# A change to a kernel

A Trainium2 kernel in Tile for eight cores. Each change is traced through the code before it is run; then its result is given, and at the end why.

## The inputs

From the reference program:

~~~python
kernel_name = 'mk_decoder_postln_d1_seqx_r4_22f595'
~~~

The reference program's inputs, by name, type and shape, before any split over the cores:

~~~text
x: bfloat16 [8, 256, 256]
ctx_768: bfloat16 [8, 77, 192]
L0_attn_W_qkv: bfloat16 [256, 768]
L0_attn_W_out: bfloat16 [256, 256]
L0_xattn_Wq: bfloat16 [256, 256]
L0_xattn_bq: bfloat16 [256]
L0_xattn_Wk: bfloat16 [192, 256]
L0_xattn_bk: bfloat16 [256]
L0_xattn_Wv: bfloat16 [192, 256]
L0_xattn_bv: bfloat16 [256]
L0_ffn_expert_sel: bfloat16 [32, 256]
L0_ffn_keys: bfloat16 [32, 256, 128]
L0_ffn_values: bfloat16 [32, 128, 256]
~~~

## The kernel

This version passes the check below.

~~~python
import concourse.bass as bass
import concourse.tile as tile
from concourse import mybir
from concourse.libnrt import PhysicalAddress, get_dma_mask_from_physical, logical_to_physical_core_id
BF = mybir.dt.bfloat16
F32 = mybir.dt.float32
I32 = mybir.dt.int32
AF = mybir.ActivationFunctionType
OP = mybir.AluOpType
AX = mybir.AxisListType
ET = mybir.EngineType
CORES = ("core_a", "core_b", "hbm")
NEG = -1e30
EPS = 1e-5
def input_shard_spec():
    return {"x": (CORES, None, None), "ctx_768": (CORES, None, None)}
def kernel(tc, ins, outs):
    nc = tc.nc
    PE, V, S, G = nc.tensor, nc.vector, nc.scalar, nc.gpsimd
    with (
        tc.sbuf_pool(name="const", bufs=1) as const,
        tc.sbuf_pool(name="work", bufs=3) as work,
        tc.sbuf_pool(name="small", bufs=6) as small,
        tc.psum_pool(name="big", bufs=4) as big,
        tc.psum_pool(name="misc", bufs=2) as misc,
        tc.psum_pool(name="accp", bufs=2) as accp,
        tc.tile_pool(name="dram", bufs=1, space=bass.MemoryType.DRAM) as dram,
    ):
        x_sb = const.tile([128, 2, 256], BF, name="x_sb")
        for t in range(2):
            nc.sync.dma_start(out=x_sb[:, t], in_=ins["x"][0, 128 * t:128 * t + 128, :])
        wq_in = ins["L0_attn_W_qkv"].rearrange("(c p) n -> p c n", p=128)
        wqkv = []
        for i in range(3):
            wqkv.append(const.tile([128, 2, 256], BF, name=f"wqkv{i}"))
        nc.scalar.dma_start(out=wqkv[1][:], in_=wq_in[:, :, 256:512])
        nc.sync.dma_start(out=wqkv[0][:], in_=wq_in[:, :, 0:256])
        nc.sync.dma_start(out=wqkv[2][:], in_=wq_in[:, :, 512:768])
        wout = const.tile([128, 2, 256], BF, name="wout")
        nc.sync.dma_start(out=wout[:], in_=ins["L0_attn_W_out"].rearrange("(c p) n -> p c n", p=128))
        ctx = const.tile([77, 192], BF, name="ctx")
        nc.sync.dma_start(out=ctx[:], in_=ins["ctx_768"][0])
        xwq = const.tile([128, 2, 256], BF, name="xwq")
        nc.sync.dma_start(out=xwq[:], in_=ins["L0_xattn_Wq"].rearrange("(c p) n -> p c n", p=128))
        xwk = const.tile([96, 2, 256], BF, name="xwk")
        nc.sync.dma_start(out=xwk[:], in_=ins["L0_xattn_Wk"].rearrange("(c p) n -> p c n", p=96))
        xwv = const.tile([97, 2, 256], BF, name="xwv")
        nc.sync.dma_start(out=xwv[0:96], in_=ins["L0_xattn_Wv"].rearrange("(c p) n -> p c n", p=96))
        nc.sync.dma_start(out=xwv[96:97, 0, :], in_=ins["L0_xattn_bv"].rearrange("(o n) -> o n", o=1))
        bk = const.tile([128, 2], BF, name="bk")
        nc.sync.dma_start(out=bk[:], in_=ins["L0_xattn_bk"].rearrange("(c p) -> p c", p=128))
        bq = const.tile([128, 2], BF, name="bq")
        nc.sync.dma_start(out=bq[:], in_=ins["L0_xattn_bq"].rearrange("(c p) -> p c", p=128))
        sel = const.tile([32, 256], BF, name="sel")
        nc.sync.dma_start(out=sel[:], in_=ins["L0_ffn_expert_sel"][:, :])
        keys = []
        vals = []
        for q in range(4):
            kt = const.tile([128, 8, 2, 128], BF, name=f"keys{q}")
            nc.sync.dma_start(out=kt[:], in_=ins["L0_ffn_keys"][8 * q:8 * q + 8].rearrange("e (p c) f -> p e c f", c=2))
            keys.append(kt)
        for q in range(4):
            vt = const.tile([128, 8, 256], BF, name=f"vals{q}")
            nc.sync.dma_start(out=vt[:], in_=ins["L0_ffn_values"][8 * q:8 * q + 8].rearrange("e f v -> f e v"))
            vals.append(vt)
        S.preload_act_table_set("natural_log_exp_and_others")
        warm = const.tile([128, 512], BF, name="warm")
        V.memset(warm[:], 0.0)
        ident = const.tile([128, 128], BF, name="ident")
        G.memset(ident[:], 0.0)
        G.affine_select(out=ident[:], in_=ident[:], pattern=[[-1, 128]], compare_op=OP.not_equal, fill=1.0, base=0, channel_multiplier=1)
        pidx = const.tile([128, 1], I32, name="pidx")
        G.iota(pidx[:], pattern=[[0, 1]], base=0, channel_multiplier=1)
        mask1 = const.tile([128, 128], BF, name="mask1")
        G.memset(mask1[:], 0.0)
        for h in range(2):
            m = mask1[64 * h:64 * h + 64, :]
            G.affine_select(out=m, in_=m, pattern=[[1, 128]], compare_op=OP.is_gt, fill=NEG, base=0, channel_multiplier=-1)
            G.affine_select(out=m, in_=m, pattern=[[-1, 128]], compare_op=OP.is_ge, fill=NEG, base=64, channel_multiplier=1)
        mask0 = const.tile([128, 128], BF, name="mask0")
        G.tensor_copy(mask0[:], mask1[:])
        G.memset(mask0[:, 0:64], NEG)
        nsel = const.tile([128, 4], BF, name="nsel")
        G.memset(nsel[:], 0.0)
        for g in range(4):
            n = nsel[32 * g:32 * g + 32]
            G.affine_select(out=n, in_=n, pattern=[[-1, 4]], compare_op=OP.not_equal, fill=-1.0, base=0, channel_multiplier=1)
        cen = const.tile([128, 2, 256], BF, name="cen")
        G.memset(cen[:], -1.0 / 256)
        for k in range(2):
            G.affine_select(out=cen[:, k, :], in_=cen[:, k, :], pattern=[[-1, 256]], compare_op=OP.not_equal, fill=255.0 / 256, base=128 * k, channel_multiplier=1)
        gath = const.tile([128, 2, 7, 256], BF, name="gath")
        mbufs = {}
        for t in range(2):
            for pr in range(2):
                mb = const.tile([128, 4, 32], BF, name=f"mbuf{t}{pr}")
                V.memset(mb[:], 0.0)
                mbufs[t, pr] = mb
        pbit = const.tile([128, 1], I32, name="pbit")
        hm = const.tile([128, 2], F32, name="hm")
        eps = const.tile([128, 1], F32, name="eps")
        V.memset(eps[:], EPS)
        logits = []
        for t in range(2):
            lg = const.tile([128, 36], F32, name=f"logits{t}")
            for i in range(4):
                G.memset(lg[:, 32 + i:33 + i], 2.0 ** (124 + i))
            logits.append(lg)
        xT = const.tile([128, 2, 320], BF, name="xT")
        V.memset(xT[:, :, 0:64], 0.0)
        qT, qz = [], []
        kz = const.tile([128, 2, 2, 320], BF, name="kz")
        kT = const.tile([128, 2, 320], BF, name="kT")
        for t in range(2):
            qT.append(const.tile([128, 2, 128], BF, name=f"qT{t}"))
            qz.append(const.tile([128, 2, 2, 128], BF, name=f"qz{t}"))
        V.memset(kz[:, :, :, 0:64], 0.0)
        V.memset(kT[:, :, 0:64], 0.0)
        V4 = const.tile([128, 4, 16, 17], BF, name="V4")
        V.memset(V4[:, :, :, 16:17], 1.0)
        cT = const.tile([97, 2, 77], BF, name="cT")
        V.memset(cT[96:97, :, :], 1.0)
        with tc.manual_schedule(engines={ET.PE, ET.DVE, ET.Activation, ET.Pool}):
            def warmup(n):
                w = big.tile([128, 256], F32, name="ps_b")
                for _ in range(n):
                    PE.matmul(w[:], lhsT=warm[:, 0:128], rhs=warm[:, 0:256], start=True, stop=True)
            def dummy(ap, n, start=False):
                for _ in range(n):
                    PE.matmul(ap, lhsT=warm[:, 0:128], rhs=warm[:, 0:256], start=start, stop=False, skip_group_check=True)
            V.tensor_single_scalar(out=pbit[:], in_=pidx[:], scalar=16, op=OP.bitwise_and)
            V.tensor_scalar(out=hm[:, 0:1], in0=pbit[:], scalar1=-1.0 / 16, scalar2=1.0, op0=OP.mult, op1=OP.add)
            V.tensor_scalar(out=hm[:, 1:2], in0=pbit[:], scalar1=1.0 / 16, scalar2=None, op0=OP.mult)
            warmup(8)
            px = [misc.tile([128, 2, 128], BF, name="ps_m") for t in range(2)]
            def x_tr(t):
                for c in range(2):
                    PE.transpose(px[t][:, c, :], x_sb[:, t, 128 * c:128 * c + 128], ident[:])
            x_tr(0)
            V.tensor_copy(xT[:, :, 64:192], px[0][:])
            warmup(2)
            def k_mm(j):
                if j == 0:
                    pk = [big.tile([128, 128], F32, name="ps_b") for m in range(2)]
                    dst = [p[:] for p in pk]
                else:
                    pk = accp.tile([128, 2, 128], F32, name="acc")
                    dst = [pk[:, m, :] for m in range(2)]
                for m in range(2):
                    for c in range(2):
                        PE.matmul(dst[m], lhsT=wqkv[1][:, c, 128 * m:128 * m + 128], rhs=xT[:, c, 64 + 128 * j:192 + 128 * j], start=c == 0, stop=c == 1)
                return pk
            def q_mm(j):
                pq = misc.tile([128, 2, 128], F32, name="ps_m")
                for m in range(2):
                    for c in range(2):
                        PE.matmul(pq[:, m, :], lhsT=wqkv[0][:, c, 128 * m:128 * m + 128], rhs=xT[:, c, 64 + 128 * j:192 + 128 * j], start=c == 0, stop=c == 1)
                return pq
            wo = const.tile([128, 2, 256], BF, name="wo")
            def center_wout():
                wsum = small.tile([128, 2], F32, name="wsum")
                junk = work.tile([128, 256], BF, name="junkw")
                for k in range(2):
                    S.activation(junk[:], wout[:, k, :], AF.Copy, scale=1.0 / 256, accum_out=wsum[:, k:k + 1])
                return wsum
            def center_wout2(wsum):
                for k in range(2):
                    G.tensor_scalar(out=wo[:, k, :], in0=wout[:, k, :], scalar1=wsum[:, k:k + 1], scalar2=None, op0=OP.subtract)
            def q_evac(j, pq):
                S.activation(qT[j][:], pq[:], AF.Copy)
            def kz_evac0(pk):
                for c in range(2):
                    V.tensor_tensor(out=kz[:, c, :, 64:192], in0=pk[c][:].unsqueeze(1).broadcast_to([128, 2, 128]), in1=hm[:].unsqueeze(2).broadcast_to([128, 2, 128]), op=OP.mult)
            def kz_evac1():
                for hp in range(2):
                    G.tensor_scalar(out=kz[:, :, hp, 192:320], in0=kT[:, :, 192:320], scalar1=hm[:, hp:hp + 1], scalar2=None, op0=OP.mult)
            def kT_evac0(pk):
                for c in range(2):
                    S.activation(kT[:, c, 64:192], pk[c][:], AF.Copy)
            def kT_evac1(pk):
                S.activation(kT[:, :, 192:320], pk[:], AF.Copy)
            def qz_evac(j, eng):
                for hp in range(2):
                    eng.tensor_scalar(out=qz[j][:, :, hp, :], in0=qT[j][:], scalar1=hm[:, hp:hp + 1], scalar2=None, op0=OP.mult)
            def v_mm(w):
                psv = accp.tile([128, 2, 256], F32, name="acc")
                for bb in range(2):
                    b = 2 * w + bb
                    for c in range(2):
                        PE.matmul(psv[:, bb, :], lhsT=xT[:, c, 64 * b:64 * b + 128], rhs=wqkv[2][:, c, :], start=c == 0, stop=c == 1)
                return psv
            def v_evac(w, psv):
                src = psv[:].rearrange("p b (h d) -> p b h d", d=16)
                for bb in range(2):
                    S.activation(V4[:, 2 * w + bb, :, 0:16], src[:, bb], AF.Copy)
            def v_evac2(w, psv):
                V.tensor_copy(V4[:, 2 * w:2 * w + 2, :, 0:16], psv[:].rearrange("p b (h d) -> p b h d", d=16))
            def s_stage(j, pr, pool=big, name="ps_b"):
                gs = (pr, pr + 2)
                ps = {g: pool.tile([128, 4, 128], F32, name=name) for g in gs}
                for par in range(2):
                    msk = mask0 if j == 0 and par == 0 else mask1
                    for g in gs:
                        r = slice(64 * (g // 2), 64 * (g // 2) + 64)
                        PE.matmul(ps[g][64 * par:64 * par + 64], lhsT=ident[r, r], rhs=msk[r].unsqueeze(1).broadcast_to([64, 4, 128]), start=True, stop=False, skip_group_check=True)
                for c in range(2):
                    for par in range(2):
                        for g in gs:
                            r = slice(32 * g, 32 * g + 32)
                            qs = 64 * par
                            PE.matmul(ps[g][64 * par:64 * par + 64, 2 * c:2 * c + 2, :], lhsT=qT[j][r, c, qs:qs + 64], rhs=kz[r, c, :, 128 * j + qs:128 * j + qs + 128], start=False, stop=True, skip_group_check=True)
                return ps
            def max_stage(j, ps, g):
                V.reduce_max(out=mbufs[j, g % 2][:, g, 0:4], in_=ps[g][:], axis=AX.X)
            def tr_pe(j, pr, n=0):
                pm = misc.tile([128, 128], BF, name="ps_m")
                for _ in range(n):
                    PE.transpose(pm[:], warm[:, 0:128], ident[:])
                PE.transpose(pm[:], mbufs[j, pr][:].rearrange("p g i -> p (g i)"), ident[:])
                return pm
            def tr_evac(pm):
                mT = work.tile([128, 128], BF, name="mT")
                V.tensor_copy(mT[:], pm[:])
                return mT
            def t_pre(j, pr):
                gs = (pr, pr + 2)
                ps = {g: big.tile([128, 4, 2, 64], F32, name="ps_b") for g in gs}
                for par in range(2):
                    msk = mask0 if j == 0 and par == 0 else mask1
                    for g in gs:
                        r = slice(64 * (g // 2), 64 * (g // 2) + 64)
                        PE.matmul(ps[g][:, :, par, :], lhsT=msk[r, :], rhs=ident[r, r].unsqueeze(1).broadcast_to([64, 4, 64]), start=par == 0, stop=False, skip_group_check=True)
                for c in range(2):
                    for par in range(2):
                        for g in gs:
                            r = slice(32 * g, 32 * g + 32)
                            qs = 64 * par
                            PE.matmul(ps[g][:, 2 * c:2 * c + 2, par, :], lhsT=kT[r, c, 128 * j + qs:128 * j + qs + 128], rhs=qz[j][r, c, :, qs:qs + 64], start=False, stop=False, skip_group_check=True)
                return ps
            def t_m(ps, pr, mT):
                gs = (pr, pr + 2)
                for i in range(4):
                    for g in gs:
                        r = slice(32 * g, 32 * g + 32)
                        PE.matmul(ps[g][:, i, :, :].rearrange("p a q -> p (a q)"), lhsT=nsel[r, i:i + 1].broadcast_to([32, 128]), rhs=mT[r, :], start=False, stop=True, skip_group_check=True)
            def exp_stage(ps, g):
                p = work.tile([128, 4, 2, 64], BF, name="p", bufs=4)
                S.activation(p[:], ps[g][:], AF.Exp, scale=0.25)
                return p
            def av_stage(j, po, g, p):
                for i in range(4):
                    h = 8 * (i // 2) + 2 * g + i % 2
                    for par in range(2):
                        PE.matmul(po[64 * par:64 * par + 64, h, :], lhsT=p[:, i, par, :], rhs=V4[:, 2 * j + par, h, :], start=True, stop=True)
            def xset1():
                pcs = misc.tile([128, 4, 78], BF, name="ps_m")
                for c in range(2):
                    PE.transpose(pcs[0:96, c, 0:77], ctx[:, 96 * c:96 * c + 96], ident[0:77, 0:77])
                for c in range(2):
                    PE.transpose(pcs[:, 2 + c, 0:32], sel[:, c::2], ident[0:32, 0:32])
                S.activation(cT[0:96], pcs[0:96, 0:2, 0:77], AF.Copy)
                selT = const.tile([128, 2, 64], BF, name="selT")
                S.activation(selT[:, :, 0:32], pcs[:, 2:4, 0:32], AF.Copy, scale=-1.0)
                S.activation(selT[:, :, 32:64], pcs[:, 2:4, 0:32], AF.Copy)
                pw = accp.tile([128, 2, 2, 128], BF, name="acc")
                for hc in range(2):
                    for dc in range(2):
                        PE.transpose(pw[:, hc, dc, :], xwq[:, dc, 128 * hc:128 * hc + 128], ident[:])
                return pw, selT
            def xset1_evac(pw):
                wqT = const.tile([128, 2, 256], BF, name="wqT")
                V.tensor_copy(wqT[:], pw[:].rearrange("p h d n -> p h (d n)"))
                return wqT
            def xset2k():
                pk = misc.tile([128, 2, 77], F32, name="ps_m")
                for m in range(2):
                    for c in range(2):
                        PE.matmul(pk[:, m, :], lhsT=xwk[:, c, 128 * m:128 * m + 128], rhs=cT[0:96, c, :], start=c == 0, stop=c == 1)
                return pk
            def xset2k_evac(pk):
                kcT = const.tile([128, 2, 77], BF, name="kcT")
                for m in range(2):
                    S.activation(kcT[:, m, :], pk[:, m, :], AF.Identity, bias=bk[:, m:m + 1])
                return kcT
            def xset2v():
                pv = accp.tile([77, 256], F32, name="acc")
                PE.matmul(pv[:], lhsT=cT[0:97, 0, :], rhs=xwv[0:97, 0, :], start=True, stop=False)
                PE.matmul(pv[:], lhsT=cT[0:96, 1, :], rhs=xwv[0:96, 1, :], start=False, stop=True)
                pvs = work.tile([77, 256], BF, name="pvs")
                vsum = small.tile([77, 1], F32, name="vsum")
                S.activation(pvs[:], pv[:], AF.Copy, accum_out=vsum[:])
                vmean = small.tile([77, 1], F32, name="vmean")
                G.tensor_scalar(out=vmean[:], in0=vsum[:], scalar1=1.0 / 256, scalar2=None, op0=OP.mult)
                vc = const.tile([77, 256], BF, name="vc")
                G.tensor_scalar(out=vc[:], in0=pvs[:], scalar1=vmean[:], scalar2=None, op0=OP.subtract)
                return vc
            def xset3(wqT, kcT):
                pa = misc.tile([128, 3, 77], F32, name="ps_m")
                for c in range(2):
                    for hc in range(2):
                        PE.matmul(pa[:, c, :], lhsT=wqT[:, hc, c::2], rhs=kcT[:, hc, :], start=hc == 0, stop=hc == 1)
                for hc in range(2):
                    PE.matmul(pa[:, 2, :], lhsT=bq[:, hc:hc + 1].broadcast_to([128, 128]), rhs=kcT[:, hc, :], start=hc == 0, stop=hc == 1)
                A = const.tile([128, 2, 77], BF, name="A")
                S.activation(A[:], pa[:, 0:2, :], AF.Copy, scale=1.0 / 16)
                c0 = const.tile([128, 77], F32, name="c0")
                S.activation(c0[:], pa[:, 2, :], AF.Copy, scale=1.0 / 16)
                return A, c0
            class Tok:
                pass
            def norm_stage(j, po):
                rd = small.tile([128, 16], F32, name="rd")
                V.reciprocal(rd[:].unsqueeze(2), po[:, :, 16:17])
                o = work.tile([128, 256], BF, name="o")
                V.tensor_tensor(out=o[:].rearrange("p (h d) -> p h d", d=16), in0=po[:, :, 0:16], in1=rd[:].unsqueeze(2).broadcast_to([128, 16, 16]), op=OP.mult)
                return o
            def proj_stage(j, o):
                pt = misc.tile([128, 2, 128], BF, name="ps_m")
                for c in range(2):
                    PE.transpose(pt[:, c, :], o[:, 128 * c:128 * c + 128], ident[:])
                oT = work.tile([128, 2, 128], BF, name="oT")
                V.tensor_copy(oT[:], pt[:])
                return oT
            def resid_mm(j):
                k_ = Tok()
                acc = accp.tile([128, 512], F32, name="acc")
                k_.T = acc[:, 0:256].rearrange("p (c n) -> p c n", c=2)
                k_.tok = acc[:, 256:512]
                xs = slice(64 + 128 * j, 192 + 128 * j)
                for k in range(2):
                    PE.matmul(k_.tok, lhsT=xT[:, k, xs], rhs=cen[:, k, :], start=k == 0, stop=False, skip_group_check=True)
                for c in range(2):
                    for k in range(2):
                        PE.matmul(k_.T[:, c, :], lhsT=cen[:, k, c::2], rhs=xT[:, k, xs], start=False, stop=False, skip_group_check=True)
                return k_
            def proj_mm(j, k_, oT):
                for k in range(2):
                    PE.matmul(k_.tok, lhsT=oT[:, k, :], rhs=wo[:, k, :], start=False, stop=False, skip_group_check=True)
                for c in range(2):
                    for k in range(2):
                        PE.matmul(k_.T[:, c, :], lhsT=wo[:, k, c::2], rhs=oT[:, k, :], start=False, stop=False, skip_group_check=True)
            def stat1(k_, mid=lambda: None):
                junk = work.tile([128, 256], BF, name="junk")
                ss = small.tile([128, 1], F32, name="ss")
                S.activation(junk[:], k_.tok, AF.Square, accum_out=ss[:])
                k_.r1T = work.tile([128, 2, 128], BF, name="r1T")
                S.activation(k_.r1T[:], k_.T, AF.Copy)
                lnv = small.tile([128, 1], F32, name="lnv")
                S.activation(lnv[:], ss[:], AF.Ln, scale=1.0 / 256, bias=eps[:])
                k_.rs1 = small.tile([128, 1], F32, name="rs1")
                S.activation(k_.rs1[:], lnv[:], AF.Exp, scale=-0.5)
                k_.sg1 = small.tile([128, 1], F32, name="sg1")
                S.activation(k_.sg1[:], lnv[:], AF.Exp, scale=0.5)
                k_.mid = mid()
                k_.e2 = small.tile([128, 1], F32, name="e2")
                k_.ss1 = ss
            def score_pe(k_, n=0):
                ps = misc.tile([128, 256], F32, name="ps_m")
                dummy(ps[:], n, True)
                ps = ps[:, 0:77]
                for c in range(2):
                    PE.matmul(ps, lhsT=k_.r1T[:, c, :], rhs=A[:, c, :], start=c == 0, stop=c == 1)
                return ps
            def score_soft(k_, ps, mid=lambda: None):
                s = work.tile([128, 77], F32, name="s2")
                V.scalar_tensor_tensor(out=s[:], in0=ps, scalar=k_.rs1[:], in1=c0[:], op0=OP.mult, op1=OP.add)
                mid()
                nm = small.tile([128, 1], F32, name="nm")
                V.reduce_max(out=nm[:], in_=s[:], axis=AX.X, negate=True)
                return s, nm
            def score_exp(s, nm):
                p = work.tile([128, 77], BF, name="p2")
                den = small.tile([128, 1], F32, name="den")
                S.activation(p[:], s[:], AF.Exp, bias=nm[:], accum_out=den[:])
                return p, den
            def score_norm(k_, p, den, mid=lambda: None):
                rd = small.tile([128, 1], F32, name="rd2")
                V.reciprocal(rd[:], den[:])
                k_.mid = mid()
                pn = work.tile([128, 77], BF, name="pn")
                V.tensor_scalar(out=pn[:], in0=p[:], scalar1=rd[:], scalar2=k_.sg1[:], op0=OP.mult, op1=OP.mult)
                V.tensor_scalar(out=k_.e2[:], in0=k_.ss1[:], scalar1=EPS / 256, scalar2=EPS * EPS, op0=OP.mult, op1=OP.add)
                return pn
            def xav_stage(k_, pn, n=0, fill=lambda: None):
                pt = misc.tile([77, 128], BF, name="ps_m")
                for _ in range(n):
                    PE.transpose(pt[:], warm[:, 0:77], ident[:])
                PE.transpose(pt[:], pn[:], ident[:])
                pts = work.tile([77, 128], BF, name="pts2")
                V.tensor_copy(pts[:], pt[:])
                res = fill()
                for c in range(2):
                    PE.matmul(k_.T[:, c, :], lhsT=vc[:, c::2], rhs=pts[:], start=False, stop=True, skip_group_check=True)
                k_.r2T = work.tile([128, 2, 128], BF, name="r2T")
                for c in range(2):
                    V.tensor_copy(k_.r2T[:, c, :], k_.T[:, c, :])
                k_.pts = pts
                return res
            def tok_mm(k_):
                PE.matmul(k_.tok, lhsT=k_.pts[:], rhs=vc[:], start=False, stop=False, skip_group_check=True)
            def stat2(k_):
                junk = work.tile([128, 256], BF, name="junk")
                ss = small.tile([128, 1], F32, name="ss")
                S.activation(junk[:], k_.tok, AF.Square, accum_out=ss[:])
                lnv = small.tile([128, 1], F32, name="lnv")
                S.activation(lnv[:], ss[:], AF.Ln, scale=1.0 / 256, bias=k_.e2[:])
                k_.rs2 = small.tile([128, 1], F32, name="rs2")
                S.activation(k_.rs2[:], lnv[:], AF.Exp, scale=-0.5)
                k_.ss2 = ss
            def eps3(k_):
                k_.e3 = small.tile([128, 1], F32, name="e3")
                V.scalar_tensor_tensor(out=k_.e3[:], in0=k_.ss2[:], scalar=1.0 / 256, in1=k_.e2[:], op0=OP.mult, op1=OP.add)
                V.tensor_scalar(out=k_.e3[:], in0=k_.e3[:], scalar1=EPS, scalar2=None, op0=OP.mult)
            def router_bank(n):
                ps = misc.tile([128, 256], F32, name="ps_m")
                dummy(ps[:], n, True)
                return ps
            def router_pe(k_, ps):
                for c in range(2):
                    PE.matmul(ps[:, 0:64], lhsT=k_.r2T[:, c, :], rhs=selT[:, c, :], start=c == 0, stop=c == 1)
            def router_stage(t, k_, ps):
                ez = small.tile([128, 32], F32, name="ez")
                S.activation(ez[:], ps[:, 0:32], AF.Exp, scale=k_.rs2[:])
                return ez
            def topk(t, ps):
                lg = logits[t]
                V.tensor_copy(lg[:, 0:32], ps[:, 32:64])
                top = small.tile([128, 8], F32, name="top")
                V.max(top[:], lg[:])
                rep = small.tile([128, 36], F32, name="rep")
                V.match_replace(out=rep[:], in_to_replace=top[:], in_values=lg[:], imm_value=-(2.0 ** 127))
                mk = small.tile([128, 32], F32, name="mk")
                V.tensor_single_scalar(out=mk[:], in_=rep[:, 0:32], scalar=-(2.0 ** 127), op=OP.is_equal)
                return mk
            def gates(ez, mk, mid=lambda f: f()):
                ez1 = small.tile([128, 32], F32, name="ez1")
                res = mid(lambda: V.tensor_scalar_add(ez1[:], ez[:], 1.0))
                gt = small.tile([128, 32], F32, name="gt")
                V.reciprocal(gt[:], ez1[:])
                gf = work.tile([128, 32], BF, name="gf")
                V.tensor_tensor(out=gf[:], in0=gt[:], in1=mk[:], op=OP.mult)
                return gf, res
            def gate_write(t, gf):
                pt = misc.tile([32, 128], BF, name="ps_m")
                PE.transpose(pt[:], gf[:], ident[:])
                gT = work.tile([32, 128], BF, name="gT")
                V.tensor_copy(gT[:], pt[:])
                gd = dram.tile([32, 128], BF, name=f"gd{t}")
                nc.sync.dma_start(out=gd[:], in_=gT[:])
                return gd
            def gate_tile(t):
                return const.tile([128, 32, 128], BF, name=f"gb{t}")
            def gate_read(gb, gd, a, b):
                nc.sync.dma_start(out=gb[:, a:b], in_=gd[a:b, :].unsqueeze(0).broadcast_to([128, b - a, 128]))
            def ffn1(t, k_, q):
                ph = big.tile([128, 4, 128], F32, name="ps_b")
                for i in range(4):
                    e = 4 * q + i
                    for c in range(2):
                        PE.matmul(ph[:, i, :], lhsT=keys[e // 8][:, e % 8, c, :], rhs=k_.r2T[:, c, :], start=c == 0, stop=c == 1)
                return ph
            def ffn1_first(k_, rp):
                ph = big.tile([128, 4, 128], F32, name="ps_b")
                for c in range(2):
                    for i in range(4):
                        PE.matmul(ph[:, i, :], lhsT=keys[0][:, i, c, :], rhs=k_.r2T[:, c, :], start=c == 0 and i == 0, stop=c == 1, skip_group_check=True)
                    if c == 0:
                        tok_mm(k_)
                        router_pe(k_, rp)
                return ph
            def relu(t, q, ph, dve=False):
                h = const.tile([128, 4, 128], BF, name=f"h{t}{q}")
                if dve:
                    V.tensor_scalar_max(h[:], ph[:], 0.0)
                else:
                    S.activation(h[:], ph[:], AF.Relu)
                return h
            def gate_mul(h, gbs, q):
                hT = work.tile([128, 4, 128], BF, name="hT", bufs=5)
                V.tensor_tensor(out=hT[:], in0=h[:], in1=gbs[:, 4 * q:4 * q + 4, :], op=OP.mult)
                return hT
            def ffn2(k_, hT, q):
                for i in range(4):
                    e = 4 * q + i
                    PE.matmul(k_.tok, lhsT=hT[:, i, :], rhs=vals[e // 8][:, e % 8, :], start=False, stop=e == 31, skip_group_check=True)
            def final_stage(k_):
                k_.mv = mv = small.tile([128, 2], F32, name="mv")
                st = small.tile([128, 6], F32, name="st")
                V.bn_stats(st[:], k_.tok)
                V.bn_aggr(mv[:], st[:])
                k_.rs = small.tile([128, 1], F32, name="rs")
                lnv = small.tile([128, 1], F32, name="lnv")
                S.activation(lnv[:], mv[:, 1:2], AF.Ln, bias=k_.e3[:])
                S.activation(k_.rs[:], lnv[:], AF.Exp, scale=-0.5)
            def final_apply(k_):
                y = work.tile([128, 256], BF, name="y")
                V.tensor_scalar(out=y[:], in0=k_.tok, scalar1=k_.mv[:, 0:1], scalar2=k_.rs[:], op0=OP.subtract, op1=OP.mult)
                return y
            k0_ = k_mm(0)
            pq = q_mm(0)
            kz_evac0(k0_)
            x_tr(1)
            q_evac(0, pq)
            S.activation(xT[:, :, 192:320], px[1][:], AF.Copy)
            qz_evac(0, V)
            kT_evac0(k0_)
            s00 = s_stage(0, 0)
            max_stage(0, s00, 0)
            max_stage(0, s00, 2)
            k1_ = k_mm(1)
            s01 = s_stage(0, 1)
            kT_evac1(k1_)
            kz_evac1()
            pq = q_mm(1)
            wsum = center_wout()
            center_wout2(wsum)
            q_evac(1, pq)
            qz_evac(1, G)
            pv0 = v_mm(0)
            v_evac(0, pv0)
            max_stage(0, s01, 1)
            m00 = tr_evac(tr_pe(0, 0))
            t00 = t_pre(0, 0)
            max_stage(0, s01, 3)
            t_m(t00, 0, m00)
            p0 = exp_stage(t00, 0)
            p2 = exp_stage(t00, 2)
            pw, selT = xset1()
            m01 = tr_evac(tr_pe(0, 1))
            wqT = xset1_evac(pw)
            t01 = t_pre(0, 1)
            t_m(t01, 1, m01)
            pk = xset2k()
            p1 = exp_stage(t01, 1)
            p3 = exp_stage(t01, 3)
            kcT = xset2k_evac(pk)
            vc = xset2v()
            G.memset(gath[:], 0.0)
            s10 = s_stage(1, 0)
            max_stage(1, s10, 0)
            po0 = accp.tile([128, 16, 17], F32, name="acc")
            av_stage(0, po0, 0, p0)
            av_stage(0, po0, 2, p2)
            av_stage(0, po0, 1, p1)
            av_stage(0, po0, 3, p3)
            o0 = norm_stage(0, po0)
            A, c0 = xset3(wqT, kcT)
            max_stage(1, s10, 2)
            k0 = resid_mm(0)
            oT0 = proj_stage(0, o0)
            s11 = s_stage(1, 1)
            m10 = tr_evac(tr_pe(1, 0))
            max_stage(1, s11, 1)
            max_stage(1, s11, 3)
            proj_mm(0, k0, oT0)
            stat1(k0)
            t10 = t_pre(1, 0)
            t_m(t10, 0, m10)
            ps = score_pe(k0)
            pden = score_soft(k0, ps)
            p0 = exp_stage(t10, 0)
            pv1 = v_mm(1)
            m11 = tr_pe(1, 1)
            m11 = tr_evac(m11)
            v_evac2(1, pv1)
            t11 = t_pre(1, 1)
            t_m(t11, 1, m11)
            pden = score_exp(*pden)
            p2 = exp_stage(t10, 2)
            pn0 = score_norm(k0, *pden)
            p1 = exp_stage(t11, 1)
            p3 = exp_stage(t11, 3)
            k1 = xav_stage(k0, pn0, 0, lambda: resid_mm(1))
            po1 = big.tile([128, 16, 17], F32, name="ps_b")
            av_stage(1, po1, 0, p0)
            av_stage(1, po1, 2, p2)
            av_stage(1, po1, 1, p1)
            av_stage(1, po1, 3, p3)
            rp = router_bank(0)
            ph = [ffn1_first(k0, rp)]
            o1 = norm_stage(1, po1)
            h0 = [relu(0, 0, ph[0])]
            stat2(k0)
            oT1 = proj_stage(1, o1)
            ph.append(ffn1(0, k0, 1))
            proj_mm(1, k1, oT1)
            eps3(k0)
            mk0 = topk(0, rp)
            h0.append(relu(0, 1, ph[1], True))
            stat1(k1, lambda: router_stage(0, k0, rp))
            ez0 = k1.mid
            ph.append(ffn1(0, k0, 2))
            ph.append(ffn1(0, k0, 3))
            ps = score_pe(k1)
            h0.append(relu(0, 2, ph[2]))
            ph.append(ffn1(0, k0, 4))
            gf0, pden = gates(ez0, mk0, lambda f: score_soft(k1, ps, f))
            pden = score_exp(*pden)
            h0.append(relu(0, 3, ph[3]))
            pn1 = score_norm(k1, *pden)
            ph.append(ffn1(0, k0, 5))
            ph.append(ffn1(0, k0, 6))
            gd0 = gate_write(0, gf0)
            gb0 = gate_tile(0)
            for a in range(0, 24, 8):
                gate_read(gb0, gd0, a, a + 8)
            h0.append(relu(0, 4, ph[4]))
            h0.append(relu(0, 5, ph[5]))
            xav_stage(k1, pn1, 0, lambda: ph.append(ffn1(0, k0, 7)))
            h0.append(relu(0, 6, ph[6]))
            rp = router_bank(0)
            ph.append(ffn1_first(k1, rp))
            stat2(k1)
            h0.append(relu(0, 7, ph[7], True))
            mk1 = topk(1, rp)
            eps3(k1)
            ez1 = router_stage(1, k1, rp)
            gf1, _ = gates(ez1, mk1)
            h1 = [relu(1, 0, ph[8])]
            for q in range(1, 8):
                ph.append(ffn1(1, k1, q))
                if q == 4:
                    gd1 = gate_write(1, gf1)
                    gate_read(gb0, gd0, 24, 32)
                    gb1 = gate_tile(1)
                    for a in range(0, 32, 8):
                        gate_read(gb1, gd1, a, a + 8)
                if q == 6:
                    hts = [gate_mul(h0[q], gb0, q) for q in range(2)]
                h1.append(relu(1, q, ph[8 + q], q in (2, 4, 6)))
            hts += [gate_mul(h0[q], gb0, q) for q in range(2, 4)]
            for q in range(8):
                if q + 4 < 8:
                    hts.append(gate_mul(h0[q + 4], gb0, q + 4))
                else:
                    hts.append(gate_mul(h1[q - 4], gb1, q - 4))
                ffn2(k0, hts[q], q)
            final_stage(k0)
            for q in range(8):
                if q + 4 < 8:
                    hts.append(gate_mul(h1[q + 4], gb1, q + 4))
                if q == 2:
                    y0 = final_apply(k0)
                ffn2(k1, hts[8 + q], q)
            final_stage(k1)
            y1 = final_apply(k1)
        ys = (y0, y1)
        with tc.collective(replica_groups=[list(range(8))], shared_outs=[gath[:]], sems=2) as cc:
            for t in range(2):
                for arm in tc.SwitchCoreId([ET.Pool], n=128):
                    rank = arm.logical % 8
                    cores = [logical_to_physical_core_id(arm.logical - rank + r, arm.node_id_4) for r in range(8)]
                    root = PhysicalAddress.from_phys(cores[0], node_id=arm.node_id_4)
                    if rank == 0:
                        total = sum(bin(get_dma_mask_from_physical(cores[r], cores[0])).count("1") for r in range(1, 8))
                        if t == 0:
                            cc.wait_entry_barrier(synchronizes=[])
                        cc.wait_inc(cc.sems[t], total, acquire=[gath[:, t]])
                    else:
                        cc.remote_dma(
                            gath[:, t, rank - 1, :], ys[t][:], remote_sem=cc.sems[t], pid=root.pnc, routing_id=arm.pa.rid,
                            dma_engine_mask=get_dma_mask_from_physical(cores[rank], cores[0]),
                        )
        for t in range(2):
            tok = slice(128 * t, 128 * t + 128)
            nc.scalar.dma_start(out=outs[0][0, tok, :], in_=ys[t][:])
            nc.sync.dma_start(out=outs[0][1:8, tok, :].rearrange("r p d -> p r d"), in_=gath[:, t])
~~~

## The check

Each version is built for the chip and then run in the instruction-level simulator with its race detector on. The run must end, and the outputs must be finite and agree with the reference within bounds. A version can fail by a data race, a semaphore race, a deadlock, NaN or inf, wrong values, a read of memory that it has not written, or a refusal by the build. The simulator fills memory that was never written with NaN and refuses most reads of bytes that still belong to an earlier tile. Tile gives a tile its slot at its first write; tiles of one tag take their slots in the order in which the code first writes them, while other ready work may be reordered; a deadlock over slots is found when the kernel is built. The race detector takes semaphore waits and drains, with what follows from them, as order. Queue order serves between TensorE's matmuls and transposes, except in the row-tile case below; on another engine it does not order a compute instruction's write after an earlier compute instruction's read, whatever the distance. It also counts as data races, when nothing orders them, two engines on one PSUM bank and 32-partition quadrant, reads included; two matmuls from different row tiles of one tiling mode into one bank and quadrant; and two Pool instructions in which different Q7 cores both read or both write the same 16 partitions, the cores being counted from each operand's start partition. A wait on an engine's compute instruction covers its earlier compute instructions. Most reads of SBUF or PSUM bytes last written under another tensor's name are refused, padding included.

## Change 1, to the kernel above

~~~diff
--- before.py
+++ after.py
@@ -71,15 +71,17 @@
         G.affine_select(out=ident[:], in_=ident[:], pattern=[[-1, 128]], compare_op=OP.not_equal, fill=1.0, base=0, channel_multiplier=1)
         pidx = const.tile([128, 1], I32, name="pidx")
         G.iota(pidx[:], pattern=[[0, 1]], base=0, channel_multiplier=1)
-        mask1 = const.tile([128, 128], BF, name="mask1")
+        mask1 = const.tile([128, 192], BF, name="mask1")
         G.memset(mask1[:], 0.0)
         for h in range(2):
-            m = mask1[64 * h:64 * h + 64, :]
+            m = mask1[64 * h:64 * h + 64, 0:128]
             G.affine_select(out=m, in_=m, pattern=[[1, 128]], compare_op=OP.is_gt, fill=NEG, base=0, channel_multiplier=-1)
             G.affine_select(out=m, in_=m, pattern=[[-1, 128]], compare_op=OP.is_ge, fill=NEG, base=64, channel_multiplier=1)
-        mask0 = const.tile([128, 128], BF, name="mask0")
-        G.tensor_copy(mask0[:], mask1[:])
+        mask0 = const.tile([128, 192], BF, name="mask0")
+        G.tensor_copy(mask0[:, 64:128], mask1[:, 64:128])
         G.memset(mask0[:, 0:64], NEG)
+        G.memset(mask0[:, 128:192], NEG)
+        G.tensor_copy(mask1[:, 128:192], mask1[:, 0:64])
         nsel = const.tile([128, 4], BF, name="nsel")
         G.memset(nsel[:], 0.0)
         for g in range(4):
@@ -110,14 +112,15 @@
         V.memset(xT[:, :, 0:64], 0.0)
         qT, qz = [], []
         kz = const.tile([128, 2, 2, 320], BF, name="kz")
-        kT = const.tile([128, 2, 320], BF, name="kT")
+        kT = const.tile([128, 2, 5, 64], BF, name="kT")
         for t in range(2):
             qT.append(const.tile([128, 2, 128], BF, name=f"qT{t}"))
             qz.append(const.tile([128, 2, 2, 128], BF, name=f"qz{t}"))
         V.memset(kz[:, :, :, 0:64], 0.0)
-        V.memset(kT[:, :, 0:64], 0.0)
+        V.memset(kT[:, :, 2], 0.0)
         V4 = const.tile([128, 4, 16, 17], BF, name="V4")
         V.memset(V4[:, :, :, 16:17], 1.0)
+        V.memset(V4[64:128, 0, :, 0:16], 0.0)
         cT = const.tile([97, 2, 77], BF, name="cT")
         V.memset(cT[96:97, :, :], 1.0)
         with tc.manual_schedule(engines={ET.PE, ET.DVE, ET.Activation, ET.Pool}):
@@ -173,28 +176,28 @@
                     V.tensor_tensor(out=kz[:, c, :, 64:192], in0=pk[c][:].unsqueeze(1).broadcast_to([128, 2, 128]), in1=hm[:].unsqueeze(2).broadcast_to([128, 2, 128]), op=OP.mult)
             def kz_evac1():
                 for hp in range(2):
-                    G.tensor_scalar(out=kz[:, :, hp, 192:320], in0=kT[:, :, 192:320], scalar1=hm[:, hp:hp + 1], scalar2=None, op0=OP.mult)
+                    G.tensor_scalar(out=kz[:, :, hp, 192:320].rearrange("p c (b n) -> p c b n", b=2), in0=kT[:, :, 1:5:3], scalar1=hm[:, hp:hp + 1], scalar2=None, op0=OP.mult)
             def kT_evac0(pk):
                 for c in range(2):
-                    S.activation(kT[:, c, 64:192], pk[c][:], AF.Copy)
+                    S.activation(kT[:, c, 0:4:3], pk[c][:].rearrange("p (b n) -> p b n", b=2), AF.Copy)
             def kT_evac1(pk):
-                S.activation(kT[:, :, 192:320], pk[:], AF.Copy)
+                S.activation(kT[:, :, 1:5:3], pk[:].rearrange("p c (b n) -> p c b n", b=2), AF.Copy)
             def qz_evac(j, eng):
                 for hp in range(2):
                     eng.tensor_scalar(out=qz[j][:, :, hp, :], in0=qT[j][:], scalar1=hm[:, hp:hp + 1], scalar2=None, op0=OP.mult)
-            def v_mm(w):
+            def v_mm():
                 psv = accp.tile([128, 2, 256], F32, name="acc")
-                for bb in range(2):
-                    b = 2 * w + bb
+                for b in range(2):
                     for c in range(2):
-                        PE.matmul(psv[:, bb, :], lhsT=xT[:, c, 64 * b:64 * b + 128], rhs=wqkv[2][:, c, :], start=c == 0, stop=c == 1)
-                return psv
-            def v_evac(w, psv):
-                src = psv[:].rearrange("p b (h d) -> p b h d", d=16)
-                for bb in range(2):
-                    S.activation(V4[:, 2 * w + bb, :, 0:16], src[:, bb], AF.Copy)
-            def v_evac2(w, psv):
-                V.tensor_copy(V4[:, 2 * w:2 * w + 2, :, 0:16], psv[:].rearrange("p b (h d) -> p b h d", d=16))
+                        PE.matmul(psv[:, b, :], lhsT=xT[:, c, 64 + 128 * b:192 + 128 * b], rhs=wqkv[2][:, c, :], start=c == 0, stop=c == 1)
+                return psv[:].rearrange("p b (h d) -> p b h d", d=16)
+            def v_evac(psv):
+                S.activation(V4[:, 1, :, 0:16], psv[:, 0], AF.Copy)
+                S.activation(V4[0:64, 0, :, 0:16], psv[0:64, 0], AF.Copy)
+            def v_evac2(psv):
+                V.tensor_copy(V4[:, 3, :, 0:16], psv[:, 1])
+                G.tensor_copy(V4[64:128, 2], V4[64:128, 1])
+                G.tensor_copy(V4[0:64, 2], V4[0:64, 3])
             def s_stage(j, pr, pool=big, name="ps_b"):
                 gs = (pr, pr + 2)
                 ps = {g: pool.tile([128, 4, 128], F32, name=name) for g in gs}
@@ -202,7 +205,7 @@
                     msk = mask0 if j == 0 and par == 0 else mask1
                     for g in gs:
                         r = slice(64 * (g // 2), 64 * (g // 2) + 64)
-                        PE.matmul(ps[g][64 * par:64 * par + 64], lhsT=ident[r, r], rhs=msk[r].unsqueeze(1).broadcast_to([64, 4, 128]), start=True, stop=False, skip_group_check=True)
+                        PE.matmul(ps[g][64 * par:64 * par + 64], lhsT=ident[r, r], rhs=msk[r, 0:128].unsqueeze(1).broadcast_to([64, 4, 128]), start=True, stop=False, skip_group_check=True)
                 for c in range(2):
                     for par in range(2):
                         for g in gs:
@@ -229,13 +232,13 @@
                     msk = mask0 if j == 0 and par == 0 else mask1
                     for g in gs:
                         r = slice(64 * (g // 2), 64 * (g // 2) + 64)
-                        PE.matmul(ps[g][:, :, par, :], lhsT=msk[r, :], rhs=ident[r, r].unsqueeze(1).broadcast_to([64, 4, 64]), start=par == 0, stop=False, skip_group_check=True)
+                        PE.matmul(ps[g][:, :, par, :], lhsT=msk[r, 64 - 64 * par:192 - 64 * par], rhs=ident[r, r].unsqueeze(1).broadcast_to([64, 4, 64]), start=par == 0, stop=False, skip_group_check=True)
                 for c in range(2):
                     for par in range(2):
                         for g in gs:
                             r = slice(32 * g, 32 * g + 32)
                             qs = 64 * par
-                            PE.matmul(ps[g][:, 2 * c:2 * c + 2, par, :], lhsT=kT[r, c, 128 * j + qs:128 * j + qs + 128], rhs=qz[j][r, c, :, qs:qs + 64], start=False, stop=False, skip_group_check=True)
+                            PE.matmul(ps[g][:, 2 * c:2 * c + 2, par, :], lhsT=kT[r, c, j:j + 3 + par:2 + par], rhs=qz[j][r, c, :, qs:qs + 64], start=False, stop=False, skip_group_check=True)
                 return ps
             def t_m(ps, pr, mT):
                 gs = (pr, pr + 2)
@@ -516,8 +519,8 @@
             center_wout2(wsum)
             q_evac(1, pq)
             qz_evac(1, G)
-            pv0 = v_mm(0)
-            v_evac(0, pv0)
+            pv = v_mm()
+            v_evac(pv)
             max_stage(0, s01, 1)
             m00 = tr_evac(tr_pe(0, 0))
             t00 = t_pre(0, 0)
@@ -528,6 +531,7 @@
             pw, selT = xset1()
             m01 = tr_evac(tr_pe(0, 1))
             wqT = xset1_evac(pw)
+            v_evac2(pv)
             t01 = t_pre(0, 1)
             t_m(t01, 1, m01)
             pk = xset2k()
@@ -559,10 +563,8 @@
             ps = score_pe(k0)
             pden = score_soft(k0, ps)
             p0 = exp_stage(t10, 0)
-            pv1 = v_mm(1)
             m11 = tr_pe(1, 1)
             m11 = tr_evac(m11)
-            v_evac2(1, pv1)
             t11 = t_pre(1, 1)
             t_m(t11, 1, m11)
             pden = score_exp(*pden)
~~~

### Trace

1. The diff, hunk by hunk.
 - mask1 and mask0 grow from 128 to 192 columns. mask0 is filled by one copy and two NEG memsets, and mask1[:, 128:192] is copied from mask1[:, 0:64].
 - kT becomes [128, 2, 5, 64]. Its zero memset moves to slot 2. V4[64:128, 0, :, 0:16] gets a zero memset.
 - kz_evac1, kT_evac0 and kT_evac1 address kT by slots.
 - v_mm becomes one call on one `acc` tile. v_evac writes V4 block 1 and half of block 0. v_evac2 writes block 3 on DVE and block 2 with two Pool copies.
 - s_stage slices the mask to 0:128. t_pre shifts its mask slice and takes a slot slice of kT.
 - Call sites: v_evac2 moves to just after xset1_evac, and the second v_mm (`pv1`) goes.

2. Mask contents. `G.memset(mask1[:], 0.0)` covers all 192 columns, and the selects fill 0:128. mask1 then holds [prev | cur | prev]. mask0 gets 64:128 from mask1 and NEG in 0:64 and in 128:192, so it holds [NEG | cur | NEG]. Every byte has a writer under its own name. The slice `64 - 64 * par:192 - 64 * par` gives 64:192, i.e. (cur, prev), for par 0 and 0:128, i.e. (prev, cur), for par 1. Each is 128 columns wide, so the stationary shape stays 64 by 128.

3. kT slots by hand. kT_evac0 writes `0:4:3`, slots 0 and 3: tokens 0–63 and 64–127. kT_evac1 writes `1:5:3`, slots 1 and 4: tokens 128–191 and 192–255. Slot 2 is the zero pad. All five slots have a writer.
 The reads `j:j+3+par:2+par` give:
 - j=0, par=0: 0:3:2, slots 0 and 2, (tokens 0–63, pad).
 - j=0, par=1: 0:4:3, slots 0 and 3, (0–63, 64–127).
 - j=1, par=0: 1:4:2, slots 1 and 3, (128–191, 64–127).
 - j=1, par=1: 1:5:3, slots 1 and 4, (128–191, 192–255).
 So par 0 is (cur, prev) and par 1 is (prev, cur), which matches step 2 in all four cases. For block 0 the pad partitions add NEG, and exp makes them 0.

4. Does kz still hold the right keys? kz_evac1 reads `kT[:, :, 1:5:3]`, [128, 2, 2, 64], into kz 192:320 viewed as [128, 2, 2, 64]. Slot 1 lands in 192:256 and slot 4 in 256:320, the old order. s_stage uses mask columns 0:128 with kz in the old order, and its result feeds only a maximum over keys. Consistent.

5. V4 must follow the key order of step 3. psv[:, 0] is tokens 0–127 (xT 64:192) and psv[:, 1] is tokens 128–255 (xT 192:320).
 - Block 0: partitions 0–63 from psv[0:64, 0], partitions 64–127 zero. Matches (0–63, pad).
 - Block 1: psv[:, 0]. Matches.
 - Block 3: psv[:, 1]. Matches.
 - Block 2: partitions 64–127 from block 1 are tokens 64–127; partitions 0–63 from block 3 are tokens 128–191. Matches (128–191, 64–127).
 The Pool copies carry all 17 columns, and column 16 was set to 1.0 by the memset over all blocks. No copy moves data across partitions. Pool touches SBUF only, as it must.

6. Is xT 192:320 written before the single v_mm? `S.activation(xT[:, :, 192:320], px[1][:], AF.Copy)` stands before s_stage(0, 0), and k_mm(1) already reads it. A tracked dependency orders it.

7. PSUM for psv: [128, 2, 256] fp32 is 2048 bytes, one bank. Group b=0 finishes before group b=1 issues its start, so clearing the bank's bits loses no open sum. By the PSUM page of the Trainium skill only bits are cleared, not data.

8. Slots of tag `acc`, two of them: k1_ (first), psv (second), pw in k1_'s place after kT_evac1. psv now lives until v_evac2. The xset2v tile needs the place of pw or psv, and both are read out earlier on DVE: xset1_evac, then v_evac2. po0, k0 and the resid tile for j=1 follow; norm_stage releases po0 before k1 needs a place. DVE's wait in v_evac2 is on PE and ACT work already issued, which needs nothing later than itself. No cycle appears; the removed pv1 takes only its own waits away.

9. Could ACT's v_evac and DVE's v_evac2 meet in one bank? They read different halves of the same bank and quadrants, which the Trainium skill's PSUM page counts as a collision even for two reads. Both go through the same tile, and Tile serializes two engines on one bank within a tensor; kz_evac0 on DVE and kT_evac0 on ACT are such a pair on pk. Closed by that tracking.

10. Pool neighbours. The first copy starts at partition 64, so its cores count from there: core 0 on 64–79. The later `vmean` operation, starting at 0 over 77 partitions, uses core 4 on 64–76. Is there an order between them? No data links them. The same kind of pair stands before the scheduled region: affine_select on nsel[96:128], then memset of cen, with no shared tile. As that program passes, Tile likely inserts the order, here too. The two copies themselves cover disjoint partitions. Copy 1 reads ACT's block 1 and copy 2 reads DVE's block 3, each through a tracked read after write; av_stage(1) on PE waits on Pool for block 2. A small doubt stays, since the manual region had no Pool operand starting off partition 0.

11. Operand forms. `lhsT=kT[r, c, j:j+3+par:2+par]` is [32, 2, 64]: a stationary operand with two free levels, block step 128 or 192 elements. The output has 128 partitions, and 2·64 = 128 agrees. The SBUF page gives an operand a start and several step/count pairs, so the encoding holds it. The TensorE page says weight loads of 128 non-fp32 columns are split into chunks of 32, packed or strided; chunks of 32 never cross a 64-wide block, but their starts are not evenly spaced. Whether the builder refuses such a pattern is not settled by printed lines. Partition slices keep the row tile of g, and the two g of a pair use separate banks, as before.

12. Weighing. Key order, mask order and V order agree in all four blocks, every new byte has a writer, and slots free in order. The riskiest access is the two-level stationary read of kT, closed by the operand layout and the 128-column count; a refusal by the build is the main residue, then the Pool copy at partition 64. The forecast is a pass.

Verdict before the run: it passes the check (chance of passing: 75 in 100).

### Result

The version was refused by the build.

~~~text
AssertionError: matmul: the stationary operand (lhsT) lowers to [[640, 32], [128, 2], [1, 64]], which must be a [K, M] pattern with exactly one free dimension (got 3 dims including the partition dim); slice or rearrange lhsT so its free dims merge (the compiler back end: "RHS AP can only have one free dimension")
~~~

## Trying a fix

Step 11 left this open. The message shows `lhsT` with 32 partitions of row 2·5·64 = 640, then two free dimensions, `[128, 2]` and `[1, 64]`; one is allowed. That is `kT[r, c, j:j + 3 + par:2 + par]` in `t_pre` at par 0: slots two apart, 128 elements. At par 1 the slots are 192 apart and fail alike, so the changed `lhsT` line is the fault. Tokens 0–63 must precede both the pad and 64–127, while 128–191 must also precede 64–127, so no single-step layout without copies serves every pair. One repair gives each load one slot and each slot its own half of the output partitions. Splitting this matmul keeps `kT`, the masks and `V4`; duplicating slots would add copies.

~~~diff
--- before.py
+++ after.py
@@ -239,5 +239,6 @@
                             r = slice(32 * g, 32 * g + 32)
                             qs = 64 * par
-                            PE.matmul(ps[g][:, 2 * c:2 * c + 2, par, :], lhsT=kT[r, c, j:j + 3 + par:2 + par], rhs=qz[j][r, c, :, qs:qs + 64], start=False, stop=False, skip_group_check=True)
+                            for hf, slot in enumerate((j, j + 2 + par)):
+                                PE.matmul(ps[g][64 * hf:64 * hf + 64, 2 * c:2 * c + 2, par, :], lhsT=kT[r, c, slot, :], rhs=qz[j][r, c, :, qs:qs + 64], start=False, stop=False, skip_group_check=True)
                 return ps
             def t_m(ps, pr, mT):
~~~

Each `lhsT` becomes 32 partitions by 64 adjacent columns. The slots are j and j + 2 + par, the same pairs as before, written to partitions 0–63 and 64–127 after the mask matmuls set the bits. `s_stage` already runs 32-row, 64-column matmuls, and each bank keeps row tile g. The new mix with 128-column matmuls is a small risk; the larger one is a hidden race at the Pool copies starting at partition 64. A pass is likelier. Chance of passing: 76 in 100.

The patched version passed the check.

The run confirms that one slot per load is accepted and that the halves, masks and `V4` agree with the reference; the patched version was not run on a chip. The patch cures the fault for the check and keeps the single `v_mm`. It gives up matmul count: 8 key matmuls per `t_pre` become 16. "each bank keeps row tile g" holds only for the 32-row matmuls; the mask ones use the 64-row `64 * (g // 2)`.

## Why change 1 failed

The deciding rule is the build's own: the stationary operand is a [K, M] pattern with exactly one free dimension. Two free levels with nonzero steps pass in a plain matmul (no DoubleRow) only where they merge, that is where the outer step equals the inner count times the inner step. Before the change, `kT[r, c, 128 * j + qs:128 * j + qs + 128]` was one contiguous run, because both `par` values took the keys in token order. The matmuls read `kz` and `V4` only as `rhs`, so this rule does not bear on their patterns.

On a chip. The build refuses this version, so no program exists and nothing reaches a chip.

The trace in hindsight. Step 11 derived the shape, "[32, 2, 64]: a stationary operand with two free levels", but then leaned on "The SBUF page gives an operand a start and several step/count pairs, so the encoding holds it". That page describes the general operand encoding; the build asks more of stationary weights, so the encoding alone could not settle the point. Step 12 then called the access "closed by the operand layout and the 128-column count", although step 11 had left it unsettled.

The printed code gave a hint: every other `lhsT` has one free step, such as `cen[:, k, c::2]`, `wqT[:, hc, c::2]` or `nsel[r, i:i + 1].broadcast_to([32, 128])`, while in the matmuls multi-level patterns appear only as `rhs` or output. The TensorE page points the same way: its fast weight load describes the weight by a single column step.

Step 10 argued partly from the passing program and left a doubt about the Pool copies. The patched version keeps both, so they were no fault for the check.

To carry over. When a change regroups a tile that feeds a matmul as `lhsT`, write out the step and count of each free level of every slice and see whether they merge into one. A column count of 128 does not settle it.
